# A change to a kernel

A Trainium2 kernel in Tile for eight cores. Each change is traced through the code before it is run; then its result is given, and at the end why.

## The inputs

From the reference program:

~~~python
kernel_name = 'mk_seq_postln_d1_jaxref_r8_ff2d49'
_drawn_inputs = setup_float32
def setup_float32(seed: int=0):
    np.random.seed(seed)
    _w = jnp.asarray
    def _L0_attn_setup():
        import jax, jax.numpy as jnp
        import numpy as np
        B, S, D = (2, 256, 256)
        H, G = (16, 4)
        HD = D // H
        KV = HD * G
        key = jax.random.key(0)
        ks = jax.random.split(key, 5)
        scale = 1.0 / np.sqrt(D)
        return {'x': jax.random.normal(ks[0], (B, S, D), dtype=jnp.float32), 'Wqkv': jax.random.normal(ks[1], (D, D + 2 * KV), dtype=jnp.float32) * scale, 'bqkv': jax.random.normal(ks[2], (D + 2 * KV,), dtype=jnp.float32) * 0.01, 'Wout': jax.random.normal(ks[3], (D, D), dtype=jnp.float32) * scale, 'bout': jax.random.normal(ks[4], (D,), dtype=jnp.float32) * 0.01}
    _L0_attn_in = _L0_attn_setup()
    def _L0_ffn_setup():
        import jax, jax.numpy as jnp
        import numpy as np
        GROUP_SIZE = 64
        def ternary_quant(w_fp32, g=GROUP_SIZE):
            w = w_fp32.astype(jnp.bfloat16)
            w_g = w.reshape(-1, g)
            scale = jnp.clip(jnp.mean(jnp.abs(w_g), axis=-1, keepdims=True), 1e-08, None)
            q = jnp.clip(jnp.round(w_g / scale), -1, 1)
            w_hat = (q * scale).reshape(w.shape)
            return w + jax.lax.stop_gradient(w_hat - w)
        def rms_norm(x):
            eps = jnp.finfo(x.dtype).eps.astype(jnp.float32)
            xf = x.astype(jnp.float32)
            inv = jax.lax.rsqrt(jnp.mean(xf * xf, axis=-1, keepdims=True) + eps)
            return (xf * inv).astype(x.dtype)
        key = jax.random.key(0)
        k1, k2, k3 = jax.random.split(key, 3)
        B, S, D = (2, 256, 256)
        H = 4 * D
        x = jax.random.normal(k1, (B, S, D), dtype=jnp.float32).astype(jnp.bfloat16)
        w_gate_up = jax.random.normal(k2, (2 * H, D), dtype=jnp.float32) * 0.02
        w_proj = jax.random.normal(k3, (D, H), dtype=jnp.float32) * 0.02
        return {'x': x, 'w_gate_up': w_gate_up, 'w_proj': w_proj}
    _L0_ffn_in = _L0_ffn_setup()
    _d = {'L0_attn_x': _L0_attn_in['x'], 'L0_attn_Wqkv': _L0_attn_in['Wqkv'], 'L0_attn_bqkv': _L0_attn_in['bqkv'], 'L0_attn_Wout': _L0_attn_in['Wout'], 'L0_attn_bout': _L0_attn_in['bout'], 'L0_ffn_w_gate_up': _L0_ffn_in['w_gate_up'], 'L0_ffn_w_proj': _L0_ffn_in['w_proj']}
    _x0 = _d['L0_attn_x']
    _d['L0_attn_x'] = jax.random.normal(jax.random.fold_in(jax.random.key(0), 1), (16, 256, 256), dtype=_x0.dtype)
    del _x0
    return _d
def setup_float32(seed=0):
    import zlib
    import numpy as np
    out = dict(_drawn_inputs(seed))
    spreads = {}
    factors = {'L0_attn_bqkv': 5.485, 'L0_attn_bout': 5.462}
    for name, (base, spread) in spreads.items():
        noise = np.random.default_rng([zlib.crc32(name.encode()), seed]).standard_normal(out[name].shape)
        drawn = base * np.exp(spread * noise) if base else spread * noise
        out[name] = jnp.asarray(drawn.astype(out[name].dtype))
    for name, factor in factors.items():
        out[name] = (out[name] * factor).astype(out[name].dtype)
    return out
def setup_inputs():
    return {k: jnp.asarray(v).astype(jnp.bfloat16) for k, v in setup_float32(0).items()}
~~~

## The kernel

This version passes the check below.

~~~python
from contextlib import ExitStack
from concourse import mybir, bass
from concourse.libnrt import ArmIdentity
from concourse.kernels.custom_comms.operand import get_peer_info
ALL = ("core_a", "core_b", "hbm")
BF = mybir.dt.bfloat16
F32 = mybir.dt.float32
ACT = mybir.ActivationFunctionType
ALU = mybir.AluOpType
AX = mybir.AxisListType
ET = mybir.EngineType
MAGIC = 12582912.0
ORDER = """
ident mset wkp wqp1 D D D D D D D D trx0 xe0 trx1 xe1 D D K0 wqp0 V1 bq bps Ve1 Q0 qsA bcol Ke0 Qe00 K1 Q1
Qe10 Qe01 D S0 Qe11 trx3 xe3 E0 S2 E2 trx2 qmA qrA Ke1 V0 D D S7 E7 xe2 Q2 S4 E4 Ve0 qzA wTA weA wsA V2 S1 E1
Qe20 Qe21 Q3 Qe30 Qe31 K3 S3 E3 S5 Ke3 PV00 K2 qsB S6 Ke2 PV01 E5 Ve2 E6 qmB N0 V3 S9 E9 PV10 qrB A0 S11 E11
Ae0 PV11 Ve3 N1 B0 L0 S8 E8 D A1 Ae1 S15 B1 E15 qzB wTB S10 S12 Lp0 Ln0 C0 PV20 E10 PV21 Ce0 E12 weB S13 E13
G00 L1 Lp1 Ln1 C1 wsB S14 E14 N2 A2 Ae2 Ce1 G03 a03 B2 L2 PV30 PV31 G10 N3 G02 m03 A3 Ae3 a00 Lp2 Ln2 C2 v00
m00 Ce2 q00 G01 a01 B3 L3 Lp3 m01 a02 q03 m02 Ln3 v10 G11 a11 q02 G21 a10 m10 G20 v20 q01 v11 a20 G23 a23 v23
m23 Y0 R0 i0 ip0 a21 C3 Ce3 m21 G22 a22 v22 m22 q23 q21 G30 z0 m20 m11 q11 G31 Y1 a30 m30 q30 q10 R1 i1 a31
m31 q31 zp0 o0 q20 q22 Y2 ip1 R2 i2 ip2 Y3 R3 z1 i3 ip3 zp1 z2 zp2 z3 o2 zp3 o3 o1 sd1 sd3 sd2 sd0
""".split()
ENG = dict(
Ae0="DVE", Ae1="DVE", Ae2="DVE", Ae3="DVE", Ce0="ACT", Ce1="DVE", Ce2="DVE", Ce3="DVE", Ke0="ACT", Ke1="DVE",
Ke2="DVE", Ke3="DVE", Ln0="DVE", Ln1="DVE", Ln2="ACT", Ln3="DVE", Qe00="DVE", Qe01="ACT", Qe10="DVE",
Qe11="DVE", Qe20="DVE", Qe21="DVE", Qe30="DVE", Qe31="DVE", Ve0="DVE", Ve1="ACT", Ve2="DVE", Ve3="DVE",
bcol="DVE", bq="DVE", m00="Pool", m10="DVE", m11="DVE", m20="DVE", m22="Pool", m23="DVE", o0="ACT", o1="ACT",
o2="DVE", o3="DVE", q00="ACT", q01="Pool", q02="Pool", q03="Pool", q10="ACT", q11="DVE", q20="ACT", q21="DVE",
q22="ACT", q23="ACT", q30="DVE", q31="DVE", qmA="Pool", qmB="Pool", qzA="DVE", qzB="Pool", wkp="Pool",
wqp0="Pool", wqp1="ACT", xe0="DVE", xe1="DVE", xe2="DVE", xe3="DVE")
CFG = dict(
mode0='s', nq0=4, late0=0, mode1='s', nq1=2, late1=1, mode2='s', nq2=4, late2=0, mode3='s', nq3=2, late3=1,
ev00=1, ev20=1, ev11=1, ev23=1, ev10=1, ev22=1)
def input_shard_spec():
    return {
        "L0_attn_x": (ALL, None, None),
        "L0_ffn_w_gate_up": (ALL, None),
        "L0_ffn_w_proj": (None, ALL),
    }
def kernel(tc, ins, outs):
    nc = tc.nc
    out = outs[0]
    x, wqkv, bqkv = ins["L0_attn_x"], ins["L0_attn_Wqkv"], ins["L0_attn_bqkv"]
    wout, bout = ins["L0_attn_Wout"], ins["L0_attn_bout"]
    wgu, wpj = ins["L0_ffn_w_gate_up"], ins["L0_ffn_w_proj"]
    phys = {ArmIdentity(k, n=128).logical: k for k in range(128)}
    p0 = ArmIdentity(phys[0], n=128).pa
    sum_incs = sum(get_peer_info(ArmIdentity(phys[r], n=128).pa, p0).peer_dma_mask.bit_count() for r in range(1, 8))
    with ExitStack() as es:
        cp = es.enter_context(tc.sbuf_pool(name="const", bufs=1))
        wk = es.enter_context(tc.sbuf_pool(name="work", bufs=6))
        ptp = es.enter_context(tc.sbuf_pool(name="pt", bufs=10))
        psc = es.enter_context(tc.psum_pool(name="psc", bufs=2))
        psb = es.enter_context(tc.psum_pool(name="psb", bufs=4))
        def T(shape, dt, name):
            return cp.tile(shape, dt, name=name)
        xs = T([128, 4, 256], BF, "xs")
        wq_raw = T([128, 2, 384], BF, "wq_raw")
        wl = T([128, 768], BF, "wl")
        brow = T([1, 384], BF, "brow")
        borow = T([1, 256], BF, "borow")
        wo = T([128, 2, 256], BF, "wo")
        ident = T([128, 128], BF, "ident")
        dz = T([128, 384], BF, "dz")
        wqp = T([128, 2, 16, 32], BF, "wqp")
        wkp = T([128, 2, 4, 32], BF, "wkp")
        ones_row = T([1, 128], BF, "ones_row")
        ones_col = T([128, 1], BF, "ones_col")
        mhalf = T([128, 1], F32, "mhalf")
        bqrow = T([1, 16, 32], BF, "bqrow")
        bkrow = T([1, 4, 32], BF, "bkrow")
        v1 = T([128, 4, 4, 17], BF, "v1")
        warm = T([128, 1], F32, "warm")
        bcol = T([128, 8], F32, "bcol")
        xT = T([128, 4, 2, 128], BF, "xT")
        kT = T([128, 4, 128], BF, "kT")
        qT = T([128, 4, 4, 128], BF, "qT")
        wall = T([128, 8, 768], BF, "wall")
        recv = T([128, 8, 4, 256], BF, "recv")
        wsend = T([128, 768], BF, "wsend")
        wabs = T([128, 12], F32, "wabs")
        wsc = T([128, 12], BF, "wsc")
        wrc = T([128, 12], F32, "wrc")
        wrt = T([128, 12, 64], BF, "wrt")
        wqz = T([128, 12, 64], BF, "wqz")
        cc = es.enter_context(tc.collective(replica_groups=[list(range(8))], shared_outs=[wall[:], recv[:]], sems=6))
        es.enter_context(tc.manual_schedule(engines={ET.PE, ET.Activation, ET.DVE, ET.Pool, ET.SP}))
        V = {"DVE": nc.vector, "Pool": nc.gpsimd}
        def copy(eng, out, in_):
            if eng == "ACT":
                nc.scalar.activation(out=out, in_=in_, func=ACT.Copy)
            else:
                V[eng].tensor_copy(out=out, in_=in_)
        flat3 = lambda t: t.rearrange("p a b -> p (a b)")
        xr = x[:, :, :].rearrange("b (j p) d -> p (b j) d", p=128)
        nc.sync.dma_start(out=xs[:, 0:2, :], in_=xr[:, 0:2, :])
        nc.scalar.dma_start(out=wq_raw[:], in_=wqkv[:, :].rearrange("(k p) n -> p k n", p=128))
        nc.sync.dma_start(out=brow[:], in_=bqkv[:].rearrange("(o n) -> o n", o=1))
        nc.sync.dma_start(out=wl[:, 0:512].rearrange("p (a d) -> p a d", a=2),
                          in_=wgu[:, :].rearrange("(a p) d -> p a d", p=128))
        nc.sync.dma_start(out=wl[:, 512:768].rearrange("p (a d) -> p a d", a=2),
                          in_=wpj[:, :].rearrange("(a p) d -> p a d", p=128))
        nc.sync.dma_start(out=xs[:, 2:4, :], in_=xr[:, 2:4, :])
        nc.sync.dma_start(out=wo[:], in_=wout[:, :].rearrange("(k p) n -> p k n", p=128))
        nc.sync.dma_start(out=borow[:], in_=bout[:].rearrange("(o n) -> o n", o=1))
        slots = {}
        def bank(name, shape, dt=F32):
            if name not in slots:
                slots[name] = psb.tile(shape, dt, name=name, tag="b")
            return slots[name]
        def pair(name):
            if name not in slots:
                slots[name] = psc.tile([128, 2, 512], F32, name=name, tag="sc")
            return slots[name]
        tasks = {}
        def task(name, fn, alloc=None):
            tasks[name] = (fn, alloc)
        def layer(name, alloc=None):
            def deco(fn):
                task(name, fn, alloc)
                return fn
            return deco
        @layer("ident")
        def _():
            nc.gpsimd.memset(ident[:], 1.0)
            nc.gpsimd.affine_select(out=ident[:], in_=ident[:], compare_op=ALU.is_equal, fill=0.0,
                                    base=0, pattern=[[-1, 128]], channel_multiplier=1)
        @layer("mset")
        def _():
            nc.vector.memset(warm[:], 0.0)
            nc.vector.memset(dz[:], 1.0)
            nc.vector.memset(bqrow[:], 0.0)
            nc.vector.memset(bkrow[:], 0.0)
            nc.vector.memset(bkrow[:, :, 16:17], 1.0)
            nc.vector.memset(ones_row[:], 1.0)
            nc.vector.memset(wqp[:, :, :, 16:32], 0.0)
            nc.vector.memset(wkp[:, :, :, 16:32], 0.0)
            nc.vector.memset(v1[:, :, :, 16:17], 1.0)
            nc.vector.memset(ones_col[:], 1.0)
            nc.vector.memset(mhalf[:], -0.5)
            nc.scalar.activation(out=warm[:], in_=warm[:], func=ACT.Exp)
        task("wkp", lambda e: copy(e, wkp[:, :, :, 0:16],
                                   wq_raw[:, :, 256:320].rearrange("p k (g d) -> p k g d", d=16)))
        for k in range(2):
            task(f"wqp{k}", lambda e, k=k: copy(e, wqp[:, k, :, 0:16],
                                                wq_raw[:, k, 0:256].rearrange("p (h d) -> p h d", d=16)))
        @layer("bq")
        def _(e):
            copy(e, bqrow[:, :, 0:16], brow[:, 0:256].rearrange("p (h d) -> p h d", d=16))
            copy(e, bkrow[:, :, 0:16], brow[:, 256:320].rearrange("p (h d) -> p h d", d=16))
        @layer("bps", lambda: bank("bps", [128, 512]))
        def _():
            bps = bank("bps", [128, 512])
            for c in range(4):
                nc.tensor.matmul(bps[:, c:c + 1], lhsT=flat3(bqrow[:, 4 * c:4 * c + 4, :]), rhs=ones_row[:, 0:1],
                                 start=True, stop=True)
            nc.tensor.matmul(bps[:, 4:5], lhsT=flat3(bkrow[:]), rhs=ones_row[:, 0:1], start=True, stop=True)
        task("bcol", lambda e: copy(e, bcol[:, 0:5], slots["bps"][:, 0:5]))
        def projections(u):
            tpn, kpn, qpn, vpn = f"tp{u}", f"kp{u}", f"qp{u}", f"vp{u}"
            @layer(f"trx{u}", lambda: bank(tpn, [128, 2, 128], BF))
            def _():
                tp = bank(tpn, [128, 2, 128], BF)
                for kc in range(2):
                    nc.tensor.transpose(tp[:, kc, :], xs[:, u, kc * 128:(kc + 1) * 128], ident[:])
            task(f"xe{u}", lambda e: copy(e, xT[:, u], slots[tpn][:]))
            @layer(f"K{u}", lambda: bank(kpn, [128, 512]))
            def _():
                kp = bank(kpn, [128, 512])
                for kc in range(2):
                    nc.tensor.matmul(kp[:, 0:128], lhsT=flat3(wkp[:, kc]), rhs=xT[:, u, kc, :],
                                     start=(kc == 0), stop=(kc == 1))
            @layer(f"Ke{u}")
            def _(e):
                if e == "ACT":
                    nc.scalar.activation(out=kT[:, u], in_=slots[kpn][:, 0:128], func=ACT.Identity, bias=bcol[:, 4:5])
                else:
                    nc.vector.tensor_scalar(out=kT[:, u], in0=slots[kpn][:, 0:128], scalar1=bcol[:, 4:5],
                                            scalar2=None, op0=ALU.add)
            @layer(f"Q{u}", lambda: bank(qpn, [128, 512]))
            def _():
                qp = bank(qpn, [128, 512])
                for c in range(4):
                    for kc in range(2):
                        nc.tensor.matmul(qp[:, c * 128:(c + 1) * 128], lhsT=flat3(wqp[:, kc, 4 * c:4 * c + 4, :]),
                                         rhs=xT[:, u, kc, :], start=(kc == 0), stop=(kc == 1))
            def q_evac(e, h):
                qp = slots[qpn]
                if e == "ACT":
                    for c in (2 * h, 2 * h + 1):
                        nc.scalar.activation(out=qT[:, u, c, :], in_=qp[:, c * 128:(c + 1) * 128], func=ACT.Identity,
                                             bias=bcol[:, c:c + 1])
                else:
                    nc.vector.tensor_tensor(
                        out=qT[:, u, 2 * h:2 * h + 2, :],
                        in0=qp[:, h * 256:(h + 1) * 256].rearrange("p (c t) -> p c t", c=2),
                        in1=bcol[:, 2 * h:2 * h + 2].unsqueeze(2).to_broadcast([128, 2, 128]), op=ALU.add)
            task(f"Qe{u}0", lambda e: q_evac(e, 0))
            task(f"Qe{u}1", lambda e: q_evac(e, 1))
            @layer(f"V{u}", lambda: bank(vpn, [128, 512]))
            def _():
                vp = bank(vpn, [128, 512])
                nc.tensor.matmul(vp[:, 0:64], lhsT=ones_row[:], rhs=brow[:, 320:384], start=True, stop=False)
                for kc in range(2):
                    nc.tensor.matmul(vp[:, 0:64], lhsT=xT[:, u, kc, :], rhs=wq_raw[:, kc, 320:384],
                                     start=False, stop=(kc == 1))
            task(f"Ve{u}", lambda e: copy(e, v1[:, u, :, 0:16], slots[vpn][:, 0:64].rearrange("p (g d) -> p g d", d=16)))
        def quant(h, g0, g1):
            n = g1 - g0
            G = slice(g0, g1)
            raw = wl[:].rearrange("p (g e) -> p g e", e=64)[:, G]
            bc = lambda t: t[:, G].unsqueeze(2).to_broadcast([128, n, 64])
            wtn = "wT" + h
            @layer("qs" + h)
            def _():
                nc.vector.tensor_reduce(out=wabs[:, G], in_=raw, axis=AX.X, op=ALU.add, apply_absolute_value=True)
                nc.vector.tensor_scalar(out=wsc[:, G], in0=wabs[:, G], scalar1=1.0 / 64, scalar2=1e-8,
                                        op0=ALU.mult, op1=ALU.max)
                nc.vector.reciprocal(out=wrc[:, G], in_=wsc[:, G])
            task("qm" + h, lambda e: V[e].tensor_tensor(out=wrt[:, G], in0=raw, in1=bc(wrc), op=ALU.mult))
            @layer("qr" + h)
            def _():
                nc.vector.tensor_scalar(out=wrt[:, G], in0=wrt[:, G], scalar1=MAGIC, scalar2=MAGIC,
                                        op0=ALU.add, op1=ALU.subtract)
                nc.vector.tensor_scalar(out=wrt[:, G], in0=wrt[:, G], scalar1=1.0, scalar2=-1.0,
                                        op0=ALU.min, op1=ALU.max)
            task("qz" + h, lambda e: V[e].tensor_tensor(out=wqz[:, G], in0=wrt[:, G], in1=bc(wsc), op=ALU.mult))
            @layer("wT" + h, lambda: bank(wtn, [128, n * 64], BF))
            def _():
                wt = bank(wtn, [128, n * 64], BF)
                wqf = wqz[:].rearrange("p g e -> p (g e)")
                for a in range(2):
                    if h == "A":
                        for kc in range(2):
                            nc.tensor.transpose(wt[:, kc * 256 + a * 128: kc * 256 + a * 128 + 128],
                                                wqf[:, a * 256 + kc * 128: a * 256 + kc * 128 + 128], ident[:])
                    else:
                        nc.tensor.transpose(wt[:, a * 128:(a + 1) * 128], wqf[:, 512 + a * 128: 640 + a * 128], ident[:])
            task("we" + h, lambda: nc.vector.tensor_copy(out=wsend[:, g0 * 64:g1 * 64], in_=slots[wtn][:]))
            @layer("ws" + h)
            def _():
                sem = cc.sems[0 if h == "A" else 5]
                dst, src = wall[:, :, g0 * 64:g1 * 64], wsend[:, g0 * 64:g1 * 64]
                inc = cc.remote_dma_broadcast_einops(dst, src, remote_sem=sem, repeat="R p f -> S p R f")
                cc.wait_inc(sem, inc, acquire=[dst])
        pts = {}
        def attention(i):
            u, gp, kb = i // 4, (i // 2) % 2, i % 2
            b = u // 2
            scn = f"sc{i}"
            @layer(f"S{i}", lambda: pair(scn))
            def _():
                sc = pair(scn)
                for k in range(2):
                    r = slice(32 * (2 * gp + k), 32 * (2 * gp + k) + 32)
                    nc.tensor.matmul(sc[:, k, :], lhsT=kT[r, 2 * b + kb, :], rhs=flat3(qT[r, u]), start=True, stop=True)
            @layer(f"E{i}")
            def _():
                pts[i] = ptp.tile([128, 2, 4, 128], BF, name="pt", tag="pt")
                nc.scalar.activation(out=pts[i][:].rearrange("p i c t -> p (i c t)"), in_=flat3(slots[scn][:]),
                                     func=ACT.Exp, scale=1.0 / 16)
            if kb == 1:
                pvn = f"pv{u}"
                @layer(f"PV{u}{gp}", (lambda: bank(pvn, [128, 512])) if gp == 0 else None)
                def _():
                    pv = bank(pvn, [128, 512])[:, 0:272].rearrange("p (h e) -> p h e", e=17)
                    for k in range(2):
                        for c in range(4):
                            for kk in range(2):
                                nc.tensor.matmul(pv[:, 4 * c + 2 * gp + k, :], lhsT=pts[4 * u + 2 * gp + kk][:, k, c, :],
                                                 rhs=v1[:, 2 * b + kk, 2 * gp + k, :], start=(kk == 0), stop=(kk == 1))
        def rsqrt_in(src, mul, eps, tag):
            r = wk.tile([128, 1], F32, name=tag, tag=tag)
            nc.vector.tensor_scalar(out=r[:], in0=src, scalar1=mul, scalar2=eps, op0=ALU.mult, op1=ALU.add)
            return r
        def pow_half(r):
            nc.gpsimd.tensor_tensor(out=r[:], in0=r[:], in1=mhalf[:], op=ALU.pow)
        def ln_stats(src, tag):
            st = wk.tile([128, 6], F32, name="st" + tag, tag="st" + tag)
            nc.vector.bn_stats(out=st[:], in_=src)
            mv = wk.tile([128, 2], F32, name="mv" + tag, tag="mv" + tag)
            nc.vector.bn_aggr(out=mv[:], in_=st[:])
            return mv, rsqrt_in(mv[:, 1:2], 1.0, 1e-5, "r" + tag)
        def ln_apply(e, dst, src, mv, r, tag):
            if e == "ACT":
                nmr = wk.tile([128, 1], F32, name="n" + tag, tag="n" + tag)
                nc.vector.tensor_scalar(out=nmr[:], in0=mv[:, 0:1], scalar1=r[:], scalar2=-1.0, op0=ALU.mult, op1=ALU.mult)
                nc.scalar.activation(out=dst, in_=src, func=ACT.Identity, scale=r[:], bias=nmr[:])
            else:
                nc.vector.tensor_scalar(out=dst, in0=src, scalar1=mv[:, 0:1], scalar2=r[:],
                                        op0=ALU.subtract, op1=ALU.mult)
        def post(u):
            otn, yn, xtn, y2n = f"ot{u}", f"y{u}", f"xt{u}", f"y2{u}"
            st = {}
            x1 = T([128, 256], BF, f"x1_{u}")
            x1T = T([128, 2, 128], BF, f"x1T_{u}")
            @layer(f"N{u}")
            def _():
                pv = slots[f"pv{u}"][:, 0:272].rearrange("p (h e) -> p h e", e=17)
                rs = wk.tile([128, 16, 1], F32, name="rs", tag="rs")
                nc.vector.reciprocal(out=rs[:], in_=pv[:, :, 16:17])
                st["on"] = wk.tile([128, 16, 16], BF, name="on", tag="on")
                nc.vector.tensor_tensor(out=st["on"][:], in0=pv[:, :, 0:16], in1=rs[:].to_broadcast([128, 16, 16]),
                                        op=ALU.mult)
            @layer(f"A{u}", lambda: bank(otn, [128, 2, 128], BF))
            def _():
                ot = bank(otn, [128, 2, 128], BF)
                onf = st["on"][:].rearrange("p h d -> p (h d)")
                for k in range(2):
                    nc.tensor.transpose(ot[:, k, :], onf[:, k * 128:(k + 1) * 128], ident[:])
            @layer(f"Ae{u}")
            def _(e):
                st["oT"] = wk.tile([128, 2, 128], BF, name="oT", tag="oT")
                copy(e, st["oT"][:], slots[otn][:])
            @layer(f"B{u}", lambda: bank(yn, [128, 512]))
            def _():
                y = bank(yn, [128, 512])[:, 0:256]
                nc.tensor.matmul(y, lhsT=ident[:], rhs=xs[:, u, :], start=True, stop=False)
                nc.tensor.matmul(y, lhsT=ones_row[:], rhs=borow[:], start=False, stop=False)
                for k in range(2):
                    nc.tensor.matmul(y, lhsT=st["oT"][:, k, :], rhs=wo[:, k, :], start=False, stop=(k == 1))
            @layer(f"L{u}")
            def _():
                st["a"] = ln_stats(slots[yn][:, 0:256], "a")
            task(f"Lp{u}", lambda: pow_half(st["a"][1]))
            task(f"Ln{u}", lambda e: ln_apply(e, x1[:], slots[yn][:, 0:256], *st["a"], "a"))
            @layer(f"C{u}", lambda: bank(xtn, [128, 2, 128], BF))
            def _():
                xt = bank(xtn, [128, 2, 128], BF)
                for k in range(2):
                    nc.tensor.transpose(xt[:, k, :], x1[:, k * 128:(k + 1) * 128], ident[:])
            task(f"Ce{u}", lambda e: copy(e, x1T[:], slots[xtn][:]))
            mode, nq, late = CFG[f"mode{u}"], CFG[f"nq{u}"], CFG[f"late{u}"]
            w = 1024 // nq
            hT = T([128, 8, 128], BF, f"hT{u}")
            hs = T([128, 8, 128], BF, f"hs{u}")
            def ffn(h):
                gun = f"gu{u}{h}"
                hh = flat3(hT[:, h * 8 // nq:(h + 1) * 8 // nq, :])
                hq = flat3(hs[:, h * 8 // nq:(h + 1) * 8 // nq, :])
                p = {}
                def alloc():
                    if late:
                        t = pair(gun)
                        return t[:, 0, 0:w], t[:, 1, 0:w]
                    if nq == 2:
                        return bank(gun, [128, 512])[:], bank(gun + "u", [128, 512])[:]
                    t = bank(gun, [128, 512])
                    return t[:, 0:w], t[:, w:2 * w]
                @layer(f"G{u}{h}", lambda: (pair(gun) if late else bank(gun, [128, 512])))
                def _():
                    p["gu"] = alloc()
                    for dst, base in zip(p["gu"], (0, 4)):
                        for i in range(8 // nq):
                            c = h * 8 // nq + i
                            for k in range(2):
                                o = k * 256 + (c % 2) * 128
                                nc.tensor.matmul(dst[:, i * 128:(i + 1) * 128], lhsT=wall[:, base + c // 2, o:o + 128],
                                                 rhs=x1T[:, k, :], start=(k == 0), stop=(k == 1))
                @layer(f"a{u}{h}")
                def _():
                    if mode == "t":
                        p["s"] = wk.tile([128, 512], F32, name="th", tag="th")[:, 0:w]
                        nc.scalar.activation(out=p["s"], in_=p["gu"][0], func=ACT.Tanh, scale=0.5)
                    else:
                        p["s"] = wk.tile([128, 512], BF, name="sg", tag="sg")[:, 0:w]
                        nc.scalar.activation(out=p["s"], in_=p["gu"][0], func=ACT.Silu)
                @layer(f"v{u}{h}")
                def _():
                    p["v"] = wk.tile([128, 512], BF, name="uv", tag="uv")[:, 0:w]
                    nc.scalar.activation(out=p["v"], in_=p["gu"][1], func=ACT.Copy)
                @layer(f"m{u}{h}")
                def _(e="DVE"):
                    if mode == "t":
                        nc.vector.scalar_tensor_tensor(out=p["s"], in0=p["s"], scalar=1.0, in1=p["gu"][0],
                                                       op0=ALU.add, op1=ALU.mult)
                    V[e].tensor_tensor(out=hh, in0=p["s"], in1=p.get("v", p["gu"][1]), op=ALU.mult)
                @layer(f"q{u}{h}")
                def _(e):
                    if e == "ACT":
                        nc.scalar.activation(out=hq, in_=hh, func=ACT.Square)
                    else:
                        V[e].tensor_tensor(out=hq, in0=hh, in1=hh, op=ALU.mult)
            for h in range(nq):
                ffn(h)
            @layer(f"Y{u}", lambda: bank(y2n, [128, 512]))
            def _():
                y2 = bank(y2n, [128, 512])
                for c in range(8):
                    nc.tensor.matmul(y2[:, 0:256], lhsT=hT[:, c, :], rhs=wall[:, c, 512:768],
                                     start=(c == 0), stop=(c == 7))
            @layer(f"R{u}")
            def _():
                for c in range(8):
                    nc.tensor.matmul(slots[y2n][:, 256:257], lhsT=hs[:, c, :], rhs=ones_col[:],
                                     start=(c == 0), stop=(c == 7))
            @layer(f"i{u}")
            def _():
                st["i"] = rsqrt_in(slots[y2n][:, 256:257], 1.0 / 1024,
                                   1.1920929e-07 * (4.0 if mode == "t" else 1.0), "ri")
            task(f"ip{u}", lambda: pow_half(st["i"]))
            @layer(f"z{u}")
            def _():
                st["z"] = wk.tile([128, 256], F32, name="z", tag="z")
                nc.vector.scalar_tensor_tensor(out=st["z"][:], in0=slots[y2n][:, 0:256], scalar=st["i"][:],
                                               in1=x1[:], op0=ALU.mult, op1=ALU.add)
                st["b"] = ln_stats(st["z"][:], "b")
            task(f"zp{u}", lambda: pow_half(st["b"][1]))
            task(f"o{u}", lambda e: ln_apply(e, recv[:, 0, u, :], st["z"][:], *st["b"], "b"))
            @layer(f"sd{u}")
            def _():
                sem = cc.sems[1 + u]
                for arm in tc.SwitchCoreId([ET.Pool], n=128):
                    rank = arm.logical % 8
                    if rank == 0:
                        cc.wait_inc(sem, sum_incs, acquire=[recv[:, :, u, :]])
                    else:
                        peer = get_peer_info(arm.pa, ArmIdentity(phys[arm.logical - rank], n=128).pa)
                        cc.remote_dma(recv[:, rank, u, :], recv[:, 0, u, :], remote_sem=sem, pid=peer.peer_pid,
                                      routing_id=peer.peer_routing_id, dma_engine_mask=peer.peer_dma_mask)
                for arm in tc.SwitchCoreId([ET.SP], n=128):
                    if arm.logical % 8 == 0:
                        nc.sync.dma_start(out=outr[:, :, u, :], in_=recv[:, :, u, :])
        outr = out[:, :, :].rearrange("(r b) (j p) d -> p r (b j) d", r=8, p=128)
        for u in range(4):
            projections(u)
            post(u)
        quant("A", 0, 8)
        quant("B", 8, 12)
        for i in range(16):
            attention(i)
        PE_TASKS = ("trx", "K", "Q", "V", "S", "PV", "A", "B", "C", "G", "Y", "R", "wT", "bps")
        PE_SKIP = ("Ke", "Qe", "Ve", "Ae", "Ce")
        is_pe = lambda n: n == "D" or (n.startswith(PE_TASKS) and not n.startswith(PE_SKIP))
        for k, n in enumerate(ORDER):
            if n == "D":
                nxt = next((m for m in ORDER[k + 1:] if m != "D" and is_pe(m)), None)
                alloc = tasks[nxt][1] if nxt else None
                if nxt and nxt.startswith(("PV", "R")) and not alloc:
                    spare = slots[f"pv{nxt[2]}" if nxt[0] == "P" else f"y2{nxt[1]}"]
                    nc.tensor.matmul(spare[:, 272:512], lhsT=dz[:, 0:128], rhs=dz[:, 128:368], start=True, stop=True)
                elif alloc:
                    t = alloc()
                    ap = t[:]
                    if len(ap.shape) == 3:
                        ap = flat3(ap)
                    if ap.dtype == BF:
                        ap = ap.bitcast(F32)
                        nc.tensor.matmul(ap[:, 0:128], lhsT=dz[:, 0:128], rhs=dz[:, 128:256], start=True, stop=True)
                        nc.tensor.matmul(ap[:, 0:128], lhsT=dz[:, 0:128], rhs=dz[:, 128:256], start=True, stop=True)
                    else:
                        nc.tensor.matmul(ap[:, 0:256], lhsT=dz[:, 0:128], rhs=dz[:, 128:384], start=True, stop=True)
                continue
            fn = tasks[n][0]
            if n in ENG:
                fn(ENG[n])
            else:
                fn()
~~~

## The check

Each version is built for the chip and then run in the instruction-level simulator with its race detector on. The run must end, and the outputs must be finite and agree with the reference within bounds. A version can fail by a data race, a semaphore race, a deadlock, NaN or inf, wrong values, a read of memory that it has not written, or a refusal by the build. The simulator fills memory that was never written with NaN and refuses most reads of bytes that still belong to an earlier tile. Tile gives a tile its slot at its first write; tiles of one tag take their slots in the order in which the code first writes them, while other ready work may be reordered; a deadlock over slots is found when the kernel is built.

## Change 1, to the kernel above

~~~diff
--- before.py
+++ after.py
@@ -11,26 +11,26 @@
 ET = mybir.EngineType
 MAGIC = 12582912.0
 ORDER = """
-ident mset wkp wqp1 D D D D D D D D trx0 xe0 trx1 xe1 D D K0 wqp0 V1 bq bps Ve1 Q0 qsA bcol Ke0 Qe00 K1 Q1
-Qe10 Qe01 D S0 Qe11 trx3 xe3 E0 S2 E2 trx2 qmA qrA Ke1 V0 D D S7 E7 xe2 Q2 S4 E4 Ve0 qzA wTA weA wsA V2 S1 E1
-Qe20 Qe21 Q3 Qe30 Qe31 K3 S3 E3 S5 Ke3 PV00 K2 qsB S6 Ke2 PV01 E5 Ve2 E6 qmB N0 V3 S9 E9 PV10 qrB A0 S11 E11
-Ae0 PV11 Ve3 N1 B0 L0 S8 E8 D A1 Ae1 S15 B1 E15 qzB wTB S10 S12 Lp0 Ln0 C0 PV20 E10 PV21 Ce0 E12 weB S13 E13
-G00 L1 Lp1 Ln1 C1 wsB S14 E14 N2 A2 Ae2 Ce1 G03 a03 B2 L2 PV30 PV31 G10 N3 G02 m03 A3 Ae3 a00 Lp2 Ln2 C2 v00
-m00 Ce2 q00 G01 a01 B3 L3 Lp3 m01 a02 q03 m02 Ln3 v10 G11 a11 q02 G21 a10 m10 G20 v20 q01 v11 a20 G23 a23 v23
-m23 Y0 R0 i0 ip0 a21 C3 Ce3 m21 G22 a22 v22 m22 q23 q21 G30 z0 m20 m11 q11 G31 Y1 a30 m30 q30 q10 R1 i1 a31
-m31 q31 zp0 o0 q20 q22 Y2 ip1 R2 i2 ip2 Y3 R3 z1 i3 ip3 zp1 z2 zp2 z3 o2 zp3 o3 o1 sd1 sd3 sd2 sd0
+mset ident D D D D D D D D trx0 bq wkp trx1 xe1 D D D K1 bps wqp0 wqp1 xe0 bcol Q1 Ke1 trx2 Qe11 qsA qmA K0 Q0
+Qe10 S5 xe2 trx3 E5 Ke0 S4 Qe00 xe3 D D K3 Ke3 E4 Q2 Qe20 S7 V0 Qe21 E7 V3 Ve3 D S11 E11 qrA Q3 qzA S9 E9 Ve0
+V2 Ve2 V1 S6 E6 Qe01 Ve1 K2 D PV10 S3 E3 Ke2 S8 E8 PV11 wTA Qe31 N1 S10 E10 D D D A1 S2 E2 PV20 S0 qsB PV21
+weA S1 wsA Ae1 E0 Qe30 B1 E1 S13 E13 qmB qrB N2 A2 qzB wTB L1 S15 E15 Ae2 Lp1 B2 S12 E12 PV00 Ln1 C1 Ce1 S14
+weB E14 L2 PV01 N0 G13 v13 wsB PV30 A0 Ae0 a13 PV31 G10 v10 B0 a10 N3 A3 Lp2 G11 a11 v11 G12 m13 q13 Ln2 C2
+Ae3 a12 B3 m10 Ce2 G21 a21 m12 m11 G23 L0 Lp0 v21 L3 Lp3 q12 q11 q10 a23 m23 Ln0 Y1 R1 i1 G20 m21 Ln3 C0 Ce0
+G22 ip1 z1 v20 C3 Ce3 a20 m20 a22 q21 m22 q22 q23 G00 a00 zp1 G30 G31 a30 o1 q20 m00 q00 G01 m30 Y2 R2 a31 m31
+Y3 q31 q30 a01 m01 q01 i2 ip2 z2 R3 i3 ip3 zp2 Y0 R0 i0 ip0 z3 zp3 z0 sd1 zp0 o3 o2 o0 sd0 sd2 sd3
 """.split()
 ENG = dict(
-Ae0="DVE", Ae1="DVE", Ae2="DVE", Ae3="DVE", Ce0="ACT", Ce1="DVE", Ce2="DVE", Ce3="DVE", Ke0="ACT", Ke1="DVE",
-Ke2="DVE", Ke3="DVE", Ln0="DVE", Ln1="DVE", Ln2="ACT", Ln3="DVE", Qe00="DVE", Qe01="ACT", Qe10="DVE",
-Qe11="DVE", Qe20="DVE", Qe21="DVE", Qe30="DVE", Qe31="DVE", Ve0="DVE", Ve1="ACT", Ve2="DVE", Ve3="DVE",
-bcol="DVE", bq="DVE", m00="Pool", m10="DVE", m11="DVE", m20="DVE", m22="Pool", m23="DVE", o0="ACT", o1="ACT",
-o2="DVE", o3="DVE", q00="ACT", q01="Pool", q02="Pool", q03="Pool", q10="ACT", q11="DVE", q20="ACT", q21="DVE",
-q22="ACT", q23="ACT", q30="DVE", q31="DVE", qmA="Pool", qmB="Pool", qzA="DVE", qzB="Pool", wkp="Pool",
-wqp0="Pool", wqp1="ACT", xe0="DVE", xe1="DVE", xe2="DVE", xe3="DVE")
+Ae0="DVE", Ae1="DVE", Ae2="DVE", Ae3="DVE", Ce0="ACT", Ce1="DVE", Ce2="DVE", Ce3="ACT", Ke0="DVE", Ke1="ACT",
+Ke2="DVE", Ke3="DVE", Ln0="ACT", Ln1="DVE", Ln2="DVE", Ln3="ACT", Qe00="DVE", Qe01="DVE", Qe10="DVE",
+Qe11="ACT", Qe20="DVE", Qe21="DVE", Qe30="DVE", Qe31="DVE", Ve0="DVE", Ve1="DVE", Ve2="DVE", Ve3="DVE",
+bcol="DVE", bq="DVE", m10="DVE", m11="DVE", m13="DVE", m20="DVE", m21="DVE", o0="DVE", o1="DVE", o2="ACT",
+o3="DVE", q00="Pool", q01="ACT", q10="DVE", q11="DVE", q12="ACT", q13="DVE", q20="Pool", q21="DVE", q22="ACT",
+q23="Pool", q30="DVE", q31="Pool", qmA="Pool", qmB="Pool", qzA="Pool", qzB="DVE", wkp="Pool", wqp0="DVE",
+wqp1="Pool", xe0="DVE", xe1="ACT", xe2="ACT", xe3="DVE")
 CFG = dict(
-mode0='s', nq0=4, late0=0, mode1='s', nq1=2, late1=1, mode2='s', nq2=4, late2=0, mode3='s', nq3=2, late3=1,
-ev00=1, ev20=1, ev11=1, ev23=1, ev10=1, ev22=1)
+mode0='s', nq0=2, late0=0, mode1='s', nq1=4, late1=1, mode2='s', nq2=4, late2=1, mode3='s', nq3=2, late3=1,
+ev13=1, ev20=1, ev11=1, ev32=1, ev21=1, ev03=1, ev33=1, ev10=1)
 def input_shard_spec():
     return {
         "L0_attn_x": (ALL, None, None),
~~~

### Trace

1. The diff, hunk by hunk.
 - `ORDER`: the whole issue order. It touches tag "b" in `psb` (4 banks), tag "sc" in `psc` (2 slots of two banks), `pt` (10 slots), the `wk` tags (6 slots each), and the places of `wsA`, `wsB` and `sd*`.
 - `ENG`: engines of evacuations, casts, squares and layer norms. The `m` entries are DVE only.
 - `CFG`: u0 becomes nq=2 late=0, u1 nq=4 late=1, u2 nq=4 late=1, and u3 is unchanged. The `ev..` keys have no reader in the printed code.

2. Does any call now miss its engine argument or gain an extra one? The tasks that need `e` (xe, Ke, Qe, Ve, Ae, Ce, Ln, q, o, wqp, wkp, bq, bcol, qm, qz) are all in `ENG`. The squares run are q00 q01 q10–q13 q20–q23 q30 q31, and all twelve are keys. m00, m01, m12, m22, m23, m30 and m31 are absent, and `def _(e="DVE")` covers them. Closed.

3. Are the new engines legal? The Trainium skill's PSUM page bars GpSimd from PSUM. Pool gets wkp, wqp1, qmA, qmB, qzA, q00, q20, q23 and q31, whose operands, `wq_raw`, `wl`, `wrt`, `hT` and `hs` among them, are all SBUF. No `m` is on Pool, so `p.get("v", p["gu"][1])` may return PSUM. DVE then has one PSUM input and one SBUF input. xe1, xe2, Ce3, Ln0, Ln3 and Qe11 on ACT read PSUM, which is allowed.

4. FFN shapes. u0: w=512, `bank(gun)` and `bank(gun + "u")` are two full banks, and `hh` is 4×128=512. u1 and u2: w=256 in `t[:, 0, 0:w]` and `t[:, 1, 0:w]`, with `hh` 256. G13 takes c=6,7, so `wall[:, 3]` and `wall[:, 7]`, with columns o up to 384+128=512, part A only. G01 has c=4..7. All fit.

5. Data order at the start. `mset` precedes the Ds (`dz`), and `ident` precedes trx0. bq follows the memsets of bqrow/bkrow. K1 has wkp and xe1 before it; bps has bq; Q1 has wqp0 and wqp1; Ke1 and Qe11 have bcol. K0 has xe0. No read precedes its writer.

6. Does tag "b" ever need a fifth bank? Unreleased tiles, in `ORDER`:
 - tp0, tp1, kp1, bps fill four. xe0 and xe1 precede Q1, bcol precedes Q1, and Ke1 precedes trx2. qp1, tp2, kp0, qp0 then hold four, and Qe11 and Qe10 free qp1 before trx3.
 - qp0 stays until Qe01. Beside it come kp3, then qp2 and vp0, then vp3 after Qe21, then qp3: at most three or four. V2/Ve2 and V1 pass, and Qe01 frees qp0 before K2.
 - qp3, kp2, pv1 are held; Ke2 frees kp2; wTA makes qp3, pv1, wTA; N1 frees pv1; A1 gives ot1, PV20 gives pv2: qp3, wTA, ot1, pv2 is four. PV21 adds none. weA, Ae1 and Qe30 free three before B1.
 - y1, ot2, wTB; Ae2 frees ot2; then y2, then pv0 makes four. Ln1 frees y1 before C1, four again. Ce1, weB and N0 release.
 - y2, pv3, ot0; Ae0; y0; N3; ot3; Ln2; xt2; Ae3; y3: never above four.
 - y21, xt0, xt3; then gu00+gu00u, freed by a00 and m00 before G01; gu01, gu01u, y22, y23 makes four at Y3; a01, m01 and z2 free three before Y0.
 The written order can therefore run serially with a free bank at each first write.

7. Would strict rotation upset that? vp0 would be the twelfth tile and land on qp0's bank, whose Qe01 stands behind Ve3 on DVE. The passing order has the same shape: there kp2 would rotate onto vp2, while Ve2 stands behind Ke2 on DVE, and it builds. Slots thus come from whatever is free, so the serial count decides. Closed.

8. Tag "sc". S5,S4; E5 before S7; E4 before the D for S11; E7 before S9; E11 before S6. The tightest run is S0, S1 with E10 and E2 already done; E0 and E1 precede S13 and S15. G13,G10; a13 and v13 precede G11; v10 and a10 precede G12. G21 takes gu11's slot (a11, v11 done); gu12 is read by m12, placed before G23. v21 frees gu21 before G20, and m23 frees gu23 before G22. G30,G31 follow m20 and m22. No cycle.

9. `pt`. E5 E4 E7 E11 E9 E6 come before PV10, which releases two. By E10, PV11 has released two more. At most eight are held, under 10. Tag "sg": twelve a's; a13 a10 a11 precede m13, and later ones interleave, so at most four live. "uv" has five tiles in all, and the statistics tags have four each.

10. Attention operands. S4 has Ke0, Qe10, Qe11; S11 has Ke3 and both Qe2x; S8 has Ke2 before it; S13 has Qe31 and Qe30. PV10 uses pts 4,5 and v1 blocks 0,1 (Ve0, Ve1 done). PV20 uses pts 8,9; PV00 pts 0,1; PV30 pts 12,13. All were exponentiated earlier.

11. The Ds. K2's D aims at PV10, whose alloc gives pv1; the D writes `[:, 0:256]`, then every head group starts afresh, and 16 groups cover columns 0–271. The three Ds before A1 write 128 fp32 columns of a 256-column bf16 tile, exactly its size, and A1's transposes overwrite. TensorE matmuls are in program order by the Trainium skill's TensorE page. Closed.

12. Does R's `start=True` harm Y in the same bank? The PSUM page says `first_mm` clears bits, not data, and each Y group has ended before its R. Y3 precedes R3 with only Y-free work on that bank between. Y1 has m10–m13, and its `wall[:, c, 512:768]` is acquired by wsB earlier. R2 has q20–q23; R0 has q00 and q01. Intact.

13. Semaphores. wsA uses sems[0], wsB sems[5], sd uses 1+u: unchanged and distinct. New is `z0 sd1 zp0 o3 o2 o0`: rank 0's Pool waits for `sum_incs` on sems[2] before zp0. Can that close a circle? A peer's sd1 needs its own o1, issued earlier, and its weights, sent by wsA and wsB earlier. It does not need rank 0's zp0. The wait ends.

14. Do o0, o2, o3 after sd1 race with it? They write `recv[:, 0, u, :]` for u=0,2,3, while sd1 reads or receives u=1. Each remaining `sd` follows its own `o`. How the builder joins Pool's tick after `SwitchCoreId` is not printed; the passing code already continues on Pool with further switches and on SP waiting for Pool's arms.

15. Layer norms: Lp precedes Ln for all four, Ln precedes C, zp precedes o, and ip precedes z. ACT forms write `nmr` on DVE first. The formulas are unchanged in mode 's'.

16. No fault follows from any step. The riskiest new place is sd1 ahead of zp0, closed by `rank == 0` alone waiting and by o1 preceding sd1. The four-bank peaks come next, closed by releases listed before each next first write. The forecast is a pass.

Verdict before the run: it passes the check (chance of passing: 87 in 100).

### Result

The version passed the check.

## Why change 1 passed

A near version read memory that it had not written, or went out of bounds:

~~~text
concourse.bass_interp.WorkerFailure: Worker process crashed during simulation: 1 (exit code 1), 2 (exit code 1), 3 (exit code 1), 4 (exit code 1), 5 (exit code 1), 6 (exit code 1), 7 (exit code 1), 8 (exit code 1)
Worker 1 raised RuntimeError: Attempt to read data for sbuf tensor dz_116 (id: 13) accessed memory that's uninitialized
(The other workers' errors are in this exception's `raised`, and on stderr.)
~~~

From that version to this one:

~~~diff
--- before.py
+++ after.py
@@ -12,5 +12,5 @@
 MAGIC = 12582912.0
 ORDER = """
-ident D D D D D D D D trx0 mset bq wkp trx1 xe1 D D D K1 bps wqp0 wqp1 xe0 bcol Q1 Ke1 trx2 Qe11 qsA qmA K0 Q0
+mset ident D D D D D D D D trx0 bq wkp trx1 xe1 D D D K1 bps wqp0 wqp1 xe0 bcol Q1 Ke1 trx2 Qe11 qsA qmA K0 Q0
 Qe10 S5 xe2 trx3 E5 Ke0 S4 Qe00 xe3 D D K3 Ke3 E4 Q2 Qe20 S7 V0 Qe21 E7 V3 Ve3 D S11 E11 qrA Q3 qzA S9 E9 Ve0
 V2 Ve2 V1 S6 E6 Qe01 Ve1 K2 D PV10 S3 E3 Ke2 S8 E8 PV11 wTA Qe31 N1 S10 E10 D D D A1 S2 E2 PV20 S0 qsB PV21
~~~

The easiest place to break is the warm-up at the head of `ORDER`. Each `D` before `trx0` runs two matmuls with `lhsT=dz[:, 0:128], rhs=dz[:, 128:256]`, and the only writer of `dz` is `nc.vector.memset(dz[:], 1.0)` inside `mset`. Tasks are called in `ORDER`'s sequence, so a reader depends only on writers that stand before it. This version begins `mset ident D D`, and the PE therefore waits for the fill.

The near version begins `ident D D D D D D D D trx0 mset`, so those eight tasks read `dz` with no earlier write. Its message names that tensor: "Attempt to read data for sbuf tensor dz_116". The only line that differs is this one, and the rule that refuses the read is the simulator's.

The other risks close in the code. At most four tag "b" tiles are unreleased at once in the written order. Three `late` blocks share the two "sc" slots, with `a`, `v` or `m` readers before each reuse. Every Pool operand is SBUF, as the Trainium skill's PSUM page demands. Putting `sd1` before `zp0` does not hold rank 0's Pool for the peers' data: `cc.wait_inc` here only declares a count, and later accesses to `recv[:, :, 1, :]` wait for it.

On a chip. No chip run of this version is shown, and a pass in the simulator leaves that open.

The trace in hindsight. Step 5 decided it: "`mset` precedes the Ds (`dz`)" is exactly what the near version lacks.

Step 13 is false where it says "rank 0's Pool waits for `sum_incs` on sems[2] before zp0". `cc.wait_inc` as called here executes nothing and holds no engine; the wait falls on rank 0's SP store of `recv[:, :, 1, :]`. There was no circle to exclude. Step 16 repeats the error in "closed by `rank == 0` alone waiting".

Step 6 is false in "tp0, tp1, kp1, bps fill four": xe1 precedes `D D D K1`, so three are unreleased at bps. Its other peaks recount to four.

Step 14 left the join of Pool and SP after `SwitchCoreId` to unprinted code and leaned on the passing kernel; step 7 inferred free-slot choice. The pass settles both for this order in the simulator.

To carry over. When a generated issue order is replaced, check that the task filling each warm-up operand, here `mset` for `dz`, stands before the first `D` as well as before the real work.
